# A change to a kernel

A Trainium2 kernel in raw Bass. Each change is traced through the code before it is run; then its result is given, and at the end why.

## The inputs

From the reference program:

~~~python
kernel_name = 'mk_gnn_preln_d1_gnn_r64_739004'
_drawn_inputs = setup_inputs
def setup_inputs(seed: int=0):
    np.random.seed(seed)
    _w = jnp.asarray
    def _rec_inputs():
        import jax
        import jax.numpy as jnp
        _gk = jax.random.key(seed)
        x = -0.000202 + 1 * jax.random.normal(jax.random.fold_in(_gk, 1), (100000, 128), jnp.float32)
        _s = jax.random.randint(jax.random.fold_in(_gk, 2), (25000,), 0, 100000, jnp.int32)
        _d = jax.random.randint(jax.random.fold_in(_gk, 3), (25000,), 0, 100000, jnp.int32)
        _loop = jnp.arange(100000, dtype=jnp.int32)
        src = jnp.concatenate([_s, _d, _loop])
        dst = jnp.concatenate([_d, _s, _loop])
        _o = jnp.argsort(dst, stable=True)
        src = src[_o]
        dst = dst[_o]
        return (x, src, dst)
    x, src, dst = _rec_inputs()
    def _L0_gnn_setup():
        import jax, jax.numpy as jnp
        import numpy as np
        N_NODES = 50000
        N_EDGES = 12500
        D_IN, D_HID, D_OUT = (128, 256, 128)
        key = jax.random.key(seed)
        ks = jax.random.split(key, 12)
        s = lambda k, fi, fo: jax.random.normal(k, (fi, fo), jnp.float32) * (1.0 / np.sqrt(fi))
        return {'features': jax.random.normal(ks[0], (N_NODES, D_IN), jnp.float32), 'ws0': s(ks[1], D_IN, D_HID), 'wn0': s(ks[2], D_IN, D_HID), 'b0': jnp.zeros((D_HID,), jnp.float32), 'ws1': s(ks[3], D_HID, D_HID), 'wn1': s(ks[4], D_HID, D_HID), 'b1': jnp.zeros((D_HID,), jnp.float32), 'ws2': s(ks[5], D_HID, D_OUT), 'wn2': s(ks[6], D_HID, D_OUT), 'b2': jnp.zeros((D_OUT,), jnp.float32), 'src': jax.random.randint(ks[7], (N_EDGES,), 0, N_NODES, jnp.int32), 'dst': jax.random.randint(ks[8], (N_EDGES,), 0, N_NODES, jnp.int32)}
    _L0_gnn_all = _L0_gnn_setup()
    _L0_gnn_in = {k: v for k, v in _L0_gnn_all.items() if k in ('ws0', 'wn0', 'b0', 'ws1', 'wn1', 'b1', 'ws2', 'wn2', 'b2')}
    del _L0_gnn_all
    return {'x': x, 'src': src, 'dst': dst, 'L0_gnn_ws0': _L0_gnn_in['ws0'], 'L0_gnn_wn0': _L0_gnn_in['wn0'], 'L0_gnn_b0': _L0_gnn_in['b0'], 'L0_gnn_ws1': _L0_gnn_in['ws1'], 'L0_gnn_wn1': _L0_gnn_in['wn1'], 'L0_gnn_b1': _L0_gnn_in['b1'], 'L0_gnn_ws2': _L0_gnn_in['ws2'], 'L0_gnn_wn2': _L0_gnn_in['wn2'], 'L0_gnn_b2': _L0_gnn_in['b2']}
def setup_inputs(seed=0):
    import zlib
    import numpy as np
    out = dict(_drawn_inputs(seed))
    spreads = {'L0_gnn_b0': (0.0, 0.1), 'L0_gnn_b1': (0.0, 0.1), 'L0_gnn_b2': (0.0, 0.1)}
    factors = {}
    for name, (base, spread) in spreads.items():
        noise = np.random.default_rng([zlib.crc32(name.encode()), seed]).standard_normal(out[name].shape)
        drawn = base * np.exp(spread * noise) if base else spread * noise
        out[name] = jnp.asarray(drawn.astype(out[name].dtype))
    for name, factor in factors.items():
        out[name] = (out[name] * factor).astype(out[name].dtype)
    return out
~~~

## The kernel

This version passes the check below. Parts that the changes do not touch are left out, as marked.

~~~python
import concourse.bass as bass
from concourse import mybir
from contextlib import ExitStack
FP32 = mybir.dt.float32
FP32R = mybir.dt.float32r
I32 = mybir.dt.int32
ALU = mybir.AluOpType
ACT = mybir.ActivationFunctionType
AX = mybir.AxisListType
P = 128
N_NODES = 100000
N_EDGES = 150000
D = 128
H = 256
PAIR = 2 * P
SLOTS = 4
PAIRS = -(-N_NODES // (PAIR * SLOTS)) * SLOTS
NODE_TILES = 2 * PAIRS
SHARED = 2
CHUNKS = 9
ACT_CHUNKS = 5
TRIPLES = -(-NODE_TILES // (3 * SLOTS)) * SLOTS
TP = -(-3 * TRIPLES // CHUNKS)
TILES = CHUNKS * TP
N_ROWS = NODE_TILES * P
N_PAD = 3 * TRIPLES * P
GROUP = 4 * P
GROUPS = N_ROWS // GROUP
ROW = 60
ROWS = N_EDGES // ROW
WIN = 300
SHARED_FROM = SHARED * TRIPLES
SHARED_CHUNK = SHARED_FROM // TP
SHARED_CHUNKS = CHUNKS - SHARED_CHUNK
EP = 125
EW = N_EDGES // EP
SENTINEL = 1 << 20
EPS = 1e-5
ROUNDS = 14
SLOT_ROWS = P
CHUNK_USES = TP // (2 * SLOTS)
ROUND_TURNS = ROUNDS // 3 + 1
TURN_ROUNDS = 3 * ROUND_TURNS
ROUND_USES = 2 * ROUND_TURNS
L1_SPLIT = 1
LAYER_MEM = 16200
GE_MEM = 2700
class Step:
    def __init__(self, use, slot, total, looped, slots):
        self.use, self.slot, self.total, self.looped, self.slots = use, slot, total, looped, slots
        self.n = use * slots + slot if not looped or slot else use * slots
        self.half = slot % 2
    def back(self, lag):
        at = self.slot - lag
        rounds = at // self.slots
        return Step(self.use + rounds if rounds else self.use, at % self.slots, self.total, self.looped, self.slots)
    def live(self):
        return self.looped or 0 <= self.n < self.total
    def has(self, earlier):
        return self.looped or self.n >= earlier
def peeled(step, first, last, total, slots=SLOTS):
    for n in range(first, last):
        step(Step(n // slots, n % slots, total, False, slots))
def looped(eng, step, first_use, last_use, total, slots=SLOTS):
    with eng.Fori(first_use, last_use) as i:
        for slot in range(slots):
            step(Step(i, slot, total, True, slots))
def pipeline(eng, step, total, lag, rounds=2, slots=SLOTS):
    assert lag < rounds * slots and total % slots == 0
    peeled(step, 0, rounds * slots, total, slots)
    looped(eng, step, rounds, total // slots, total, slots)
    peeled(step, total, total + lag, total, slots)
def build(nc, x, src, dst, dst_starts, windows, ws0, wn0, b0, ws1, wn1, b1, ws2, wn2, b2, out):
    p_dram = nc.dram_tensor("p_rows", [N_ROWS, H], FP32).ap()
    q_dram = nc.dram_tensor("q_rows", [N_ROWS, H], FP32).ap()
    z_dram = nc.dram_tensor("z_rows", [N_ROWS, D], FP32).ap()
    h0_sums = nc.dram_tensor("h0_sums", [N_ROWS, D], FP32).ap()
    p_sums = nc.dram_tensor("p_sums", [N_ROWS, H], FP32).ap()
    z_sums = nc.dram_tensor("z_sums", [N_ROWS, D], FP32).ap()
    y_dram = nc.dram_tensor("y_rows", [N_PAD, D], FP32).ap()
    degree_dram = nc.dram_tensor("general_degrees", [N_ROWS, 1], FP32).ap()
    src_flat = src.rearrange("(p w) -> p w", w=EW)
    dst_flat = dst.rearrange("(p w) -> p w", w=EW)
    with ExitStack() as ctx:
        def sb(name, shape, dt=FP32):
            return ctx.enter_context(nc.sbuf_tensor(name, shape, dt))
        def sem(name):
            return ctx.enter_context(nc.semaphore(name))
        def sems(name, n=SLOTS):
            return [sem(f"{name}{i}") for i in range(n)]
# ... lines 91 to 94 left out
        ident = sb("ident", [P, P])
        ones = sb("ones", [P, P])
        eps_col = sb("eps_col", [P, 1])
        minus_ones = sb("minus_ones", [P, 4])
# ... lines 99 to 113 left out
        def part(a, b):
            at = taken[0]
            taken[0] += a * b
            assert taken[0] <= LAYER_MEM
            return layer_mem[:, at:at + a * b].rearrange("p (a b) -> p a b", a=a)
        weights = layer_mem[:, 0:8 * H].rearrange("p (k n) -> p k n", k=8)
        dst_all = sb("dst_all", [EP, EW], I32)
        dst_next = sb("dst_next", [EP - 1, 2], I32)
        WIDE = CHUNKS * WIN
        def wide_part(i):
            return layer_mem[0:TP, i * WIDE:(i + 1) * WIDE].rearrange("p (c w) -> p c w", c=CHUNKS)
# ... lines 125 to 149 left out
        triple_node = sb("triple_node", [P, TRIPLES * 2 * SHARED])
        spare = [win_mem[:, 1712 + i * SHARED_FROM:1712 + (i + 1) * SHARED_FROM] for i in range(4)]
        shared_t, shared_empty = (t.bitcast(FP32) for t in spare[0:2])
        shared_i, merged_i = spare[2:4]
        best_now = [sb(f"best_now{i}", [TP, 8]) for i in range(3)]
        edge_count = sb("edge_count", [TP, CHUNKS])
        over = sb("over", [TP, CHUNKS + 2 * SHARED_CHUNKS])
        faults = sb("faults", [P, 8])
        fault_sum = sb("fault_sum", [P, 1])
        loaded_rows = [sb(f"loaded_rows{i}", [P, 2 * H]) for i in range(SLOTS)]
        stored_rows = [sb(f"stored_rows{i}", [P, 2 * H]) for i in range(SLOTS)]
        raw = [t[:, :].rearrange("p (j f) -> p j f", j=4) for t in loaded_rows]
        stats = [sb(f"stats{i}", [P, 4, 6]) for i in range(2)]
        moments = [sb(f"moments{i}", [P, 4, 2]) for i in range(2)]
        std = [sb(f"std{i}", [P, 4]) for i in range(2)]
        rstd = [sb(f"rstd{i}", [P, 4]) for i in range(2)]
        shift = [sb(f"shift{i}", [P, 4]) for i in range(2)]
        minus_mean = [sb(f"minus_mean{i}", [P, 4]) for i in range(2)]
        h_own = [sb(f"h_own{i}", [P, 2, D]) for i in range(2)]
        h_nbr = [sb(f"h_nbr{i}", [P, 2, D + 2]) for i in range(2)]
        own = [t[:, :].rearrange("p (j f) -> p j f", j=2) for t in loaded_rows]
        nbr = [part(2, H) for i in range(SLOTS)]
        nbr_hi = [sb(f"nbr_hi{i}", [P, L1_SPLIT, H], FP32R) for i in range(2)]
        nbr_lo = [sb(f"nbr_lo{i}", [P, L1_SPLIT, H], FP32R) for i in range(2)]
        gather_at = [sb(f"gather_at{i}", [P, SHARED], I32) for i in range(SLOTS)]
        select = [sb(f"select{i}", [P, 2, P], FP32R) for i in range(2)]
# ... lines 176 to 200 left out
        ge_taken = [0]
        def ge_part(rows, width):
            at = ge_taken[0]
            ge_taken[0] += width
            assert ge_taken[0] <= GE_MEM
            return wf_key_mem[0:rows, at:at + width]
        zero_rows = ge_part(P, 4 * H)
        ge_dst_b = ge_part(EP, EP)
# ... lines 209 to 228 left out
        ps_agg, ps_turn = (ctx.enter_context(nc.psum_tensor(f"ps_{k}", [P, 512], FP32)) for k in ("agg", "turn"))
        ps_hid = [ctx.enter_context(nc.psum_tensor(f"ps_hid{i}", [P, 512], FP32)) for i in range(2)]
        ps_out = [ctx.enter_context(nc.psum_tensor(f"ps_out{i}", [P, 1024], FP32)) for i in range(2)]
        row_sums = [ps_agg[:, :], ps_turn[:, :], ps_hid[0][:, :], ps_hid[1][:, :]]
        l1_turn = [ps_out[0][:, i * 512:(i + 1) * 512] for i in range(2)]
        l1_out = [ps_out[1][:, i * 512:(i + 1) * 512] for i in range(2)]
# ... lines 235 to 253 left out
        class Layer:
            def __init__(self, n):
# ... lines 256 to 263 left out
                self.stored = sems(f"stored_{n}_")
                if n == 1:
                    self.nbr_hi_ready = sem("nbr_hi_ready")
                    self.nbr_split = sem("nbr_split")
                if n < 2:
                    self.agg_ready = sem(f"agg_ready_{n}")
                    self.turned = sem(f"turned_{n}")
                    self.hi_ready = sem(f"turned_hi_ready_{n}")
                    self.lo_ready = sem(f"turned_lo_ready_{n}")
                    self.dense_done = sem(f"dense_done_{n}")
                if n == 0:
                    self.stats_done = sem("stats_done")
                    self.moments_ready = sem("moments_ready")
                    self.mean_turned = sem("mean_turned")
                    self.std_ready = sem("std_ready")
                    self.rstd_ready = sem("rstd_ready")
                    self.shift_ready = sem("shift_ready")
                    self.normed = sem("normed")
                    self.own_added = sem("own_added")
                    self.degree_done = sem("degree_done")
                    self.recip_done = sem("inv_degree_done")
                    self.scale_ready = sem("scale_ready")
                    self.hid_done = sem("hid_done")
                    self.h1_made = sem("h1_made")
                    self.h1_hi_ready = sem("h1_hi_ready")
# ... lines 289 to 300 left out
        L0, L1, L2 = Layer(0), Layer(1), Layer(2)
# ... lines 302 to 311 left out
        def pair_rows(table, s):
            return table[bass.ds(s.n * PAIR, PAIR), :].rearrange("(j p) f -> p j f", p=P)
        def triple_rows(table, s):
            return table.rearrange("(j r) f -> r j f", j=3)[bass.ds(s.n * P, P), :, :]
        def all_stored(eng, stored, per_slot):
            for one in stored:
                eng.wait_ge(one, per_slot * 16)
        SLOT_USES = PAIRS // SLOTS
        TRIPLE_USES = TRIPLES // SLOTS
        CHUNK_ORDER = [c for one in zip(range(ACT_CHUNKS, CHUNKS), range(ACT_CHUNKS)) for c in one]
        CHUNK_ORDER += [c for c in range(CHUNKS) if c not in CHUNK_ORDER]
        GENERAL = [(x, h0_sums, D), (p_dram, p_sums, H), (z_dram, z_sums, D)]
        ZERO_ROWS = 4 * P
        def chunk_uses(c):
            return c * CHUNK_USES, min((c + 1) * CHUNK_USES, SLOT_USES)
        def run_uses(eng, step, first, last, peel):
            split = min(max(first, peel), last)
            peeled(step, first * SLOTS, split * SLOTS, PAIRS)
            if split < last:
                looped(eng, step, split, last, PAIRS)
        block = ctx.enter_context(nc.Block())
        @block.sync
        def _(sp):
# ... lines 335 to 354 left out
            def general(pass_no):
                table, sums, width = GENERAL[pass_no]
                with sp.If(sp.value_load(general_flag[0:1, 0:1], min_val=0, max_val=1) != 0):
# ... lines 358 to 373 left out
                    if pass_no > 0:
                        rows, added = [None, (q_dram, p_sums), (y_dram, z_sums)][pass_no]
                        sp.wait_ge(ge_put[pass_no], 16 * EW)
                        with sp.Fori(0, NODE_TILES) as i:
                            tile_rows = bass.ds(i * P, P)
                            sp.dma_start(ge_tile[:, 0:width], rows[tile_rows, :]).then_inc(ge_tile_loaded, 16)
                            sp.dma_start(ge_tile[:, H:H + width], added[tile_rows, :]).then_inc(ge_tile_loaded, 16)
                            sp.wait_ge(ge_tile_made, i + (before + 1))
                            sp.sem_inc(sp_may_load, 1)
                            sp.dma_start(rows[tile_rows, :], ge_tile[:, 0:width]).then_inc(ge_tile_stored, 16)
                            sp.wait_ge(ge_tile_stored, i * 16 + (before * 16 + 16))
                            sp.sem_inc(sp_may_load, 1)
# ... lines 386 to 390 left out
            def load_own(layer, table, width, s, freed):
                if not s.live():
                    return
                if s.has(SLOTS):
                    sp.wait_ge(freed, s.back(SLOTS).n + 1)
                    sp.sem_inc(sp_may_load, 1)
                sp.dma_start(own[s.slot][:, :, 0:width], pair_rows(table, s)).then_inc(layer.own_loaded[s.slot], 16)
            def layer0_transfers(s):
                if s.live():
                    if s.has(SLOTS):
                        sp.wait_ge(L0.normed, s.back(SLOTS).n + 1)
                        sp.sem_inc(sp_may_load, 1)
                    sp.dma_start(raw[s.slot][:, 0:2, :], pair_rows(x, s)).then_inc(L0.own_loaded[s.slot], 16)
                t = s.back(9)
                if t.live():
                    sp.wait_ge(L0.rows_ready, t.n + 1)
                    sp.sem_inc(sp_may_load, 1)
                    sp.dma_start(pair_rows(p_dram, t), p_out[t.slot][:, :, :]).then_inc(L0.stored[t.slot], 16)
                    sp.dma_start(pair_rows(q_dram, t), q_out[t.slot][:, :, :]).then_inc(L0.stored[t.slot], 16)
# ... lines 410 to 414 left out
            def layer1_transfers(s):
                load_own(L1, q_dram, H, s, L1.agg_ready)
                t = s.back(8)
                if t.live():
                    sp.wait_ge(L1.rows_ready, t.n + 1)
                    sp.sem_inc(sp_may_load, 1)
                    sp.dma_start(pair_rows(z_dram, t), z_out[t.slot][:, :, :]).then_inc(L1.stored[t.slot], 16)
                    sp.dma_start(pair_rows(y_dram, t), y_out[t.slot][:, :, :]).then_inc(L1.stored[t.slot], 16)
# ... lines 423 to 425 left out
            def layer2_loads(s):
                if s.live():
                    if s.has(SLOTS):
                        sp.wait_ge(L2.y_added, s.back(SLOTS).n + 1)
                        sp.wait_ge(L2.x_added, s.back(SLOTS).n + 1)
                        sp.sem_inc(sp_may_load, 1)
                    sp.dma_start(triple_own[s.slot], triple_rows(y_dram, s)).then_inc(L2.own_loaded[s.slot], 16)
                    sp.dma_start(triple_x[s.slot], triple_rows(x, s)).then_inc(L2.x_loaded[s.slot], 16)
# ... lines 434 to 437 left out
        def _(pool):
# ... lines 439 to 442 left out
            for q in range(SLOTS):
                pool.memset(raw[q][:, 2:4, :], 0.0).then_inc(nbr_cleared, 1)
            for q in range(2):
                pool.memset(h_nbr[q][:, :, D:D + 2], 1.0).then_inc(nbr_cleared, 1)
# ... lines 447 to 492 left out
            def general(pass_no):
                with pool.If(pool.value_load(general_flag[0:1, 0:1], min_val=0, max_val=1) != 0):
                    general_sums(pass_no)
            def layer0_gathers(table, rows, by_chunk):
                def step(first):
                    if first.live():
                        if first.has(SLOTS):
                            pool.wait_ge(L0.gathered[first.slot], first.use * 32)
                        pool.tensor_copy(gather_at[first.slot][:, 0:2], slot_index[:, bass.ds(first.n * 2, 2)]
                                         ).then_inc(L0.index_copied, 1)
                    s = first.back(1)
                    if s.live():
                        if s.has(SLOTS):
                            pool.wait_ge(L0.normed, s.back(SLOTS).n + 1)
                        pool.wait_ge(L0.index_copied, s.n + 1)
                        pool.sem_inc(pool_may_go, 1)
                        for j in range(2):
                            pool.indirect_dma_start(raw[s.slot][0:rows, 2 + j, :], None, table,
                                                    bass.IndirectOffsetOnAxis(gather_at[s.slot][0:rows, j:j + 1], axis=0),
                                                    bounds_check=last_row, oob_is_err=False
                                                    ).then_inc(L0.gathered[s.slot], 16)
                    t, u = first.back(2), first.back(3)
                    if t.live():
                        pool.wait_ge(L0.moments_ready, t.n + 1)
                        pool.tensor_tensor(minus_mean[t.half][:, :], moments[t.half][:, :, 0], minus_ones[:, :], ALU.mult
                                           ).then_inc(L0.mean_turned, 1)
                        pool.wait_ge(L0.mean_turned, t.n + 1)
                        pool.wait_ge(L0.rstd_ready, t.n + 1)
                        if t.has(2):
                            pool.wait_ge(L0.normed, t.back(2).n + 1)
                        pool.tensor_tensor(shift[t.half][:, :], minus_mean[t.half][:, :], rstd[t.half][:, :], ALU.mult
                                           ).then_inc(L0.shift_ready, 1)
                    if u.live():
                        two = bass.ds(u.n * 2, 2)
                        pool.wait_ge(L0.recip_done, u.n + 1)
                        pool.tensor_tensor(self_scale[:, two], inv_degree[:, two], fast[:, :].to_broadcast([P, 2]),
                                           ALU.mult).then_inc(L0.scale_ready, 1)
                if not by_chunk:
                    pipeline(pool, step, PAIRS, 3)
# ... lines 532 to 536 left out
            def gathers(layer, table, rows_in, freed, width):
                def gather(s):
                    if s.has(SLOTS):
                        pool.wait_ge(freed, s.back(SLOTS).n + 1)
                    pool.wait_ge(layer.index_copied, s.n + 1)
                    pool.sem_inc(pool_may_go, 1)
                    for j in range(2):
                        pool.indirect_dma_start(rows_in[s.slot][0:SLOT_ROWS, j, 0:width], None, table,
                                                bass.IndirectOffsetOnAxis(gather_at[s.slot][0:SLOT_ROWS, j:j + 1], axis=0),
                                                bounds_check=last_row, oob_is_err=False
                                                ).then_inc(layer.gathered[s.slot], 16)
                pipeline(pool, gather, PAIRS, 0)
            def triple_gathers(s):
                if s.has(SLOTS):
                    pool.wait_ge(L2.summed, s.back(SLOTS).n + 1)
                pool.wait_ge(L2.index_copied, s.n + 1)
                pool.sem_inc(pool_may_go, 1)
                for j in range(SHARED):
                    pool.indirect_dma_start(triple_rows_in[s.slot][:, j, :], None, z_dram,
                                            bass.IndirectOffsetOnAxis(gather_at[s.slot][:, j:j + 1], axis=0),
                                            bounds_check=last_row, oob_is_err=False
                                            ).then_inc(L2.gathered[s.slot], 16)
# ... lines 559 to 575 left out
        def _(act):
            act.wait_ge(const_made, 1)
            act.activation(ge_alone[:, :], eps_col[:, :], ACT.Sign)
            act.wait_ge(starts_loaded, 16)
            for c in range(ACT_CHUNKS):
                if c:
                    act.wait_ge(counted, c)
                act.activation(scratch_act, starts_b, ACT.Sign, scale=-1.0, bias=from_first[:, c:c + 1],
                               accum_out=below[:, c:c + 1]).then_inc(counted, 1)
            act.wait_ge(w_loaded, 16 * 7)
# ... lines 586 to 589 left out
            for c in range(CHUNKS):
                act.activation(wf_apart[:, c, :], win_dst[:, c, :], ACT.Abs, bias=from_middle[:, c:c + 1]
                               ).then_inc(ranked, 1)
            for c in range(CHUNKS):
                act.activation(wf_rank[:, c, :], win_dst[:, c, :], ACT.Identity, bias=tile_base[:, c:c + 1]
                               ).then_inc(ranked, 1)
            act.wait_ge(loops_found, 1)
# ... lines 597 to 601 left out
            def flagged():
                return act.value_load(general_flag[0:1, 0:1], min_val=0, max_val=1) != 0
            def nbr_hi_part(layer, s, tiles, width):
                if not s.live():
                    return
                act.wait_ge(layer.gathered[s.slot], (s.use + 1) * 32)
                if s.has(2):
                    act.wait_ge(layer.summed, s.back(2).n + 1)
                act.activation(nbr_hi[s.half][:, 0:tiles, 0:width], nbr[s.slot][:, 0:tiles, 0:width], ACT.Copy
                               ).then_inc(layer.nbr_hi_ready, 1)
            def layer0(general):
                def step(first):
                    t = first.back(3)
                    if t.live():
                        act.wait_ge(L0.recip_done, t.n + 1)
                        act.wait_ge(L0.own_added, t.n + 1)
                        for j in range(2):
                            last = act.activation(agg[t.half][:, j, 0:D], agg[t.half][:, j, 0:D], ACT.Copy,
                                                  scale=inv_degree[:, bass.ds(t.n * 2 + j, 1)])
                        last.then_inc(L0.agg_ready, 1)
                    t = first.back(1)
                    if t.live():
                        act.wait_ge(L0.moments_ready, t.n + 1)
                        act.activation(std[t.half][:, :], moments[t.half][:, :, 1], ACT.Sqrt, bias=eps_col[:, :]
                                       ).then_inc(L0.std_ready, 1)
                    t = first.back(4)
                    if t.live():
                        act.wait_ge(L0.hid_done, t.n + 1)
                        if t.has(2):
                            act.wait_ge(L0.h1_lo_ready, t.back(2).n + 1)
                        for m in range(2):
                            last = act.activation(h1[t.half][:, m, :], ps_hid[t.half][:, m * PAIR:(m + 1) * PAIR],
                                                  ACT.Relu, bias=b0_col[:, m:m + 1])
                        last.then_inc(L0.h1_made, 1)
                    t = first.back(3)
                    if t.live():
                        act.wait_ge(L0.turned, t.n + 1)
                        if t.has(2):
                            act.wait_ge(L0.hid_done, t.back(2).n + 1)
                        act.activation(cat_hi[t.half][:, :, :], ps_turn[:, :].rearrange("p (k n) -> p k n", k=2),
                                       ACT.Copy).then_inc(L0.hi_ready, 1)
                    t = first.back(4)
                    if t.live():
                        act.wait_ge(L0.h1_made, t.n + 1)
                        if t.has(2):
                            act.wait_ge(L0.dense_done, t.back(2).n + 1)
                        act.activation(hid_hi[t.half][:, :, :], h1[t.half][:, :, :], ACT.Copy
                                       ).then_inc(L0.h1_hi_ready, 1)
                    t = first.back(1)
                    if t.live():
                        act.wait_ge(L0.shift_ready, t.n + 1)
                        if t.has(2):
                            act.wait_ge(L0.summed, t.back(2).n + 1)
                            act.wait_ge(L0.turned, t.back(2).n + 1)
                        for j in range(4):
                            rows = h_own[t.half][:, j, :] if j < 2 else h_nbr[t.half][:, j - 2, 0:D]
                            if general and j >= 2:
                                last = act.activation(rows, raw[t.slot][:, j, :], ACT.Copy)
                            else:
                                last = act.activation(rows, raw[t.slot][:, j, :], ACT.Relu,
                                                      bias=shift[t.half][:, j:j + 1], scale=rstd[t.half][:, j:j + 1])
                        last.then_inc(L0.normed, 1)
                return step
            act.wait_ge(nbr_cleared, SLOTS + 3)
            act.wait_ge(flag_set, 1)
            with act.If(flagged()):
                with act.Fori(0, EW) as i:
                    act.wait_ge(ge_var_ready, i + 1)
                    act.activation(ge_std[:, :], ge_moments[:, 1:2], ACT.Sqrt, bias=eps_col[0:EP, :]
                                   ).then_inc(ge_std_ready, 1)
                pipeline(act, layer0(True), PAIRS, 4)
# ... lines 673 to 675 left out
            def layer1(first):
# ... lines 677 to 684 left out
                if first.live():
# ... lines 686 to 688 left out
                    act.activation(select[first.half][:, :, :], distance[first.half][:, :, :], ACT.Relu, scale=-1.0,
                                   bias=ones[:, 0:1]).then_inc(L1.selected, 1)
                t = first.back(5)
                if t.live():
# ... lines 693 to 706 left out
            def layer2(s):
                if s.live():
# ... lines 709 to 717 left out
                    act.activation(triple_select[s.half][:, :, :], triple_distance[s.half][:, :, :], ACT.Relu,
                                   scale=-1.0, bias=ones[:, 0:1]).then_inc(L2.selected, 1)
                u = s.back(3)
                if u.live():
# ... lines 722 to 725 left out
        def _(dve):
# ... lines 727 to 740 left out
            def own_step(ins):
                done[0] += 1
                ins.then_inc(prep, 1)
                dve.wait_ge(prep, done[0])
# ... lines 745 to 817 left out
            def read_strips(c):
                dve.wait_ge(keys_turned, c + 1)
                own_step(dve.tensor_copy(keys_t[:, c * TP:(c + 1) * TP], strips[0]))
                if c >= SHARED_CHUNK:
                    shared_column_turned(c, 0).then_inc(strips_read, 1)
            def read_last_strip(c):
                dve.wait_ge(shared_turned, c - SHARED_CHUNK + 1)
                shared_column_turned(c, 1).then_inc(shared_read, 1)
            def chunk_tables(c):
                tiles = slice(c * TP, (c + 1) * TP)
                dve.tensor_scalar(empty_t[:, tiles], keys_t[:, tiles], 0.0, -float(SENTINEL), op0=ALU.is_equal,
                                  op1=ALU.mult)
                own_step(dve.tensor_scalar(key_i[:, tiles], keys_t[:, tiles], -1.0, None, op0=ALU.add))
                dve.tensor_scalar(slot_index[:, tiles], key_i[:, tiles], 7, None, op0=ALU.logical_shift_right)
                own_step(dve.tensor_scalar(node_i[:, tiles], key_i[:, tiles], P - 1, None, op0=ALU.bitwise_and))
                dve.tensor_tensor(slot_node[:, tiles], node_i[:, tiles], empty_t[:, tiles], ALU.add
                                  ).then_inc(tables_made, 1)
                dve.wait_ge(tables_made, c + 1)
            read_strips(0)
            chunk_tables(0)
            def rounds_ahead(c):
                return ROUNDS + (c - 1) * TURN_ROUNDS
            def round_of(c, h):
                def count(turn):
                    return turn * 3 + h
                def find():
                    dve.max(best_now[h][:, :], wf_key[:, c, :]).then_inc(keys_ready, 1)
                def take(turn):
                    n = count(turn)
                    dve.wait_ge(keys_ready, n + rounds_ahead(c) + 1)
                    dve.tensor_copy(keys[:, c, bass.ds(n * 8, 8)], best_now[h][:, :]).then_inc(keys_put, 1)
                    dve.match_replace(wf_key[:, c, :], best_now[h][:, :], wf_key[:, c, :], 0.0).then_inc(keys_taken, 1)
                def taken(turn):
                    n = count(turn)
                    dve.wait_ge(keys_taken, n + rounds_ahead(c) + 1)
                    dve.wait_ge(keys_put, n + rounds_ahead(c) - ROUNDS + 1)
                return find, take, taken
            def shared_columns(c):
                dve.wait_ge(keys_put, TURN_ROUNDS * c)
                for j in range(SHARED):
                    ranks = len(range(j, P, SHARED))
                    last = dve.tensor_copy(shared_keys[:, j * SHARED_CHUNKS + c - SHARED_CHUNK, P - ranks:P][:, ::-1],
                                           keys[:, c, j::SHARED])
                last.then_inc(shared_made, 1)
            def shared_column_turned(c, j):
                at = j * TRIPLES + (c - SHARED_CHUNK) * TP
                return dve.tensor_copy(shared_t[:, at:at + TP], strips[1 - j])
            n_own = SHARED_FROM
            blocks = triple_node[:, :].rearrange("p (s b) -> p b s", b=2 * SHARED)
            def merge_keys():
                dve.wait_ge(shared_read, SHARED_CHUNKS)
                own_step(dve.tensor_tensor(keys_t[:, 0:n_own], keys_t[:, 0:n_own], shared_t[:, :], ALU.add))
            def integer_keys():
                dve.tensor_scalar(merged_i[:, :], keys_t[:, 0:n_own], -1.0, None, op0=ALU.add)
                own_step(dve.tensor_scalar(shared_i[:, :], shared_t[:, :], -1.0, None, op0=ALU.add))
            def triple_indices():
                dve.tensor_scalar(shared_empty[:, :], shared_t[:, :], 0.0, -float(SENTINEL), op0=ALU.is_equal,
                                  op1=ALU.mult)
                own_step(dve.tensor_scalar(triple_index[:, :].rearrange("p (s j) -> p j s", j=SHARED),
                                           merged_i[:, :].rearrange("p (j s) -> p j s", j=SHARED), 7, None,
                                           op0=ALU.logical_shift_right))
            def own_blocks():
                own_step(dve.tensor_scalar(shared_i[:, :], shared_i[:, :], P - 1, None, op0=ALU.bitwise_and))
                own_step(dve.tensor_copy(blocks[:, 0:SHARED, :],
                                         slot_node[:, 0:n_own].rearrange("p (j s) -> p j s", j=SHARED)))
            def shared_blocks():
                own_step(dve.tensor_tensor(blocks[:, SHARED:2 * SHARED, :],
                                           shared_i[:, :].rearrange("p (j s) -> p j s", j=SHARED),
                                           shared_empty[:, :].rearrange("p (j s) -> p j s", j=SHARED), ALU.add))
            def general(pass_no):
                table, sums, width = GENERAL[pass_no]
                with dve.If(dve.value_load(general_flag[0:1, 0:1], min_val=0, max_val=1) != 0):
# ... lines 890 to 900 left out
                        def mine(ins):
                            own[0] += 1
                            ins.then_inc(ge_dve, 1)
                            dve.wait_ge(ge_dve, i * steps + (taken + own[0]))
# ... lines 905 to 940 left out
                    if pass_no > 0:
                        with dve.Fori(0, NODE_TILES) as i:
# ... lines 943 to 946 left out
                            if pass_no == 1:
# ... lines 948 to 951 left out
                                made = dve.scalar_tensor_tensor(ge_tile[:, 0:width], b1_rows[:, :], ge_alone[:, :],
                                                                ge_tile[:, 0:width], op0=ALU.mult, op1=ALU.add)
                            made.then_inc(ge_tile_made, 1)
                        dve.wait_ge(ge_tile_made, before + NODE_TILES)
# ... lines 956 to 958 left out
                    if with_degree:
# ... lines 960 to 963 left out
                        dve.tensor_scalar(base_degree[:, 0:NODE_TILES], ge_base[:, :], 1.0, None, op0=ALU.max)
                        dve.tensor_scalar(slot_node[:, 0:NODE_TILES], ge_base[:, :], 0.0, iota_col[:, :], op0=ALU.mult,
                                          op1=ALU.add).then_inc(ge_nodes_set, 1)
                        dve.wait_ge(ge_nodes_set, 3)
            def copies_index(s):
                if not s.live():
                    return
                if s.has(SLOTS):
                    dve.wait_ge(L1.gathered[s.slot], s.use * 32)
                dve.tensor_copy(gather_at[s.slot][:, 0:2], slot_index[:, bass.ds(s.n * 2, 2)]
                                ).then_inc(L1.index_copied, 1)
            def nbr_lo_part(layer, s, tiles, width):
                if not s.live():
                    return
                dve.wait_ge(layer.nbr_hi_ready, s.n + 1)
                if s.has(2):
                    dve.wait_ge(layer.summed, s.back(2).n + 1)
                dve.tensor_tensor(nbr_lo[s.half][:, 0:tiles, 0:width], nbr[s.slot][:, 0:tiles, 0:width],
                                  nbr_hi[s.half][:, 0:tiles, 0:width].bitcast(FP32), ALU.subtract
                                  ).then_inc(layer.nbr_split, 1)
            def means(layer, s, width, added):
                dve.wait_ge(layer.summed, s.n + 1)
                if s.has(2):
                    dve.wait_ge(layer.turned, s.back(2).n + 1)
                for j in range(2):
                    last = dve.scalar_tensor_tensor(agg[s.half][:, j, 0:width],
                                                    row_sums[s.slot][:, j * H:j * H + width],
                                                    inv_degree[:, bass.ds(s.n * 2 + j, 1)],
                                                    added[:, j, 0:width], op0=ALU.mult, op1=ALU.add)
                last.then_inc(layer.agg_ready, 1)
            general(0)
            def layer0(first, with_sums=None):
                t = first.back(1)
                if t.live():
                    dve.wait_ge(L0.own_loaded[t.slot], (t.use + 1) * 16)
                    dve.wait_ge(L0.gathered[t.slot], (t.use + 1) * 32)
                    for j in range(4):
                        last = dve.bn_stats(stats[t.half][:, j, :], raw[t.slot][:, j, :])
                    last.then_inc(L0.stats_done, 1)
                v = first.back(5)
                if v.live():
                    dve.wait_ge(L0.h1_hi_ready, v.n + 1)
                    if v.has(2):
                        dve.wait_ge(L0.dense_done, v.back(2).n + 1)
                    dve.tensor_tensor(hid_lo[v.half][:, :, :], h1[v.half][:, :, :],
                                      hid_hi[v.half][:, :, :].bitcast(FP32), ALU.subtract).then_inc(L0.h1_lo_ready, 1)
                if t.live():
                    if t.has(2):
                        dve.wait_ge(L0.shift_ready, t.back(2).n + 1)
                        dve.wait_ge(L0.summed, t.back(2).n + 1)
                    dve.wait_ge(L0.stats_done, t.n + 1)
                    wide = [P, 2, P]
                    dve.tensor_tensor(select[t.half][:, :, :],
                                      iota_row[:, :].rearrange("p (a n) -> p a n", a=1).to_broadcast(wide),
                                      slot_node[:, bass.ds(t.n * 2, 2)].rearrange("p (j a) -> p j a", a=1)
                                      .to_broadcast(wide), ALU.is_equal).then_inc(L0.selected, 1)
                    for j in range(4):
                        last = dve.bn_aggr(moments[t.half][:, j, :], stats[t.half][:, j, :])
                    last.then_inc(L0.moments_ready, 1)
                t = first.back(6)
                if t.live():
                    dve.wait_ge(L0.dense_done, t.n + 1)
                    if t.has(SLOTS):
                        dve.wait_ge(L0.stored[t.slot], t.use * 32)
                    dve.tensor_tensor(p_out[t.slot][:, :, :],
                                      ps_out[t.half][:, :].rearrange("p (j f) -> p j f", j=2)[:, :, 0:H],
                                      b1_rows[:, :].rearrange("p (a f) -> p a f", a=1).to_broadcast([P, 2, H]),
                                      ALU.add).then_inc(L0.p_ready, 1)
                u = first.back(1)
                if u.live():
                    dve.wait_ge(L0.std_ready, u.n + 1)
                    if u.has(2):
                        dve.wait_ge(L0.normed, u.back(2).n + 1)
                    dve.reciprocal(rstd[u.half][:, :], std[u.half][:, :]).then_inc(L0.rstd_ready, 1)
                s = first.back(2)
                if s.live():
# ... lines 1040 to 1042 left out
                    two = bass.ds(s.n * 2, 2)
                    rows = ps_agg[:, :].rearrange("p (j f) -> p j f", j=2)
                    if with_sums:
                        with_sums()
                    dve.scalar_tensor_tensor(degree[s.half][:, :], rows[:, :, D], fast[:, :], base_degree[:, two],
                                             op0=ALU.mult, op1=ALU.add).then_inc(L0.degree_done, 1)
                    dve.scalar_tensor_tensor(agg[s.half][:, :, 0:D], h_own[s.half][:, :, :], fast[:, :],
                                             rows[:, :, 0:D], op0=ALU.mult, op1=ALU.add).then_inc(L0.own_added, 1)
                    dve.wait_ge(L0.degree_done, s.n + 1)
                    dve.reciprocal(inv_degree[:, two], degree[s.half][:, :]).then_inc(L0.recip_done, 1)
                if t.live():
                    dve.wait_ge(L0.p_ready, t.n + 1)
                    dve.wait_ge(L0.scale_ready, t.n + 1)
                    for j in range(2):
                        last = dve.scalar_tensor_tensor(q_out[t.slot][:, j, :], p_out[t.slot][:, j, :],
                                                        self_scale[:, bass.ds(t.n * 2 + j, 1)],
                                                        ps_out[t.half][:, j * 2 * H + H:(j + 1) * 2 * H],
                                                        op0=ALU.mult, op1=ALU.add)
                    last.then_inc(L0.rows_ready, 1)
                t = first.back(3)
                if t.live():
                    dve.wait_ge(L0.hi_ready, t.n + 1)
                    if t.has(2):
                        dve.wait_ge(L0.hid_done, t.back(2).n + 1)
                    dve.tensor_tensor(cat_lo[t.half][:, :, :], ps_turn[:, :].rearrange("p (k n) -> p k n", k=2),
                                      cat_hi[t.half][:, :, :].bitcast(FP32), ALU.subtract).then_inc(L0.lo_ready, 1)
            dve.wait_ge(nbr_cleared, SLOTS + 3)
            dve.wait_ge(bias_loaded, 32)
            FIND_AT, TAKE_AT = (0, 3, 6), (1, 4, 7)
# ... lines 1072 to 1185 left out
        def _(pe):
# ... lines 1187 to 1205 left out
            def turn_shared(c):
                pe.wait_ge(strips_read, c - SHARED_CHUNK + 1)
                nc.tensor.matmul(strips[0], shared_keys[:, SHARED_CHUNKS + c - SHARED_CHUNK, :], ident[0:TP, 0:TP],
                                 is_transpose=True, start=True, stop=True).then_inc(shared_turned, 1)
            turn_chunk(0)
            def general(pass_no):
                table, sums, width = GENERAL[pass_no]
                with pe.If(pe.value_load(general_flag[0:1, 0:1], min_val=0, max_val=1) != 0):
# ... lines 1214 to 1216 left out
                    with pe.Fori(0, EW) as i:
# ... lines 1218 to 1222 left out
                        if pass_no == 0:
                            pe.wait_ge(ge_msg_ready, i + 1)
                        nc.tensor.matmul(ps_hid[0][0:EP, 0:width], ge_same[:, :], ge_msg[:, 0:width],
                                         start=True, stop=True).then_inc(ge_summed, 1)
                    pe.wait_ge(ge_new_ready, first + EW)
# ... lines 1228 to 1231 left out
            def product(o, pairs):
                terms = [t for (a_hi, a_lo), (b_hi, b_lo) in pairs
                         for t in ((a_hi, b_hi), (a_hi, b_lo), (a_lo, b_hi))]
                for n, (a, b) in enumerate(terms):
                    ins = nc.tensor.matmul(o, a, b, start=n == 0, stop=n == len(terms) - 1)
                return ins
            def layer0(s, ahead_of_sums=None):
# ... lines 1239 to 1250 left out
                if t.live():
# ... lines 1252 to 1258 left out
                    for j in range(2):
                        last = nc.tensor.matmul(ps_agg[:, j * H:j * H + D + 2], select[t.half][:, j, :].bitcast(FP32),
                                                h_nbr[t.half][:, j, :], start=True, stop=True)
                    last.then_inc(L0.summed, 1)
                t = s.back(3)
                if t.live():
                    pe.wait_ge(L0.agg_ready, t.n + 1)
                    if t.has(1):
                        pe.wait_ge(L0.lo_ready, t.back(1).n + 1)
                    for j in range(2):
                        for k, rows in enumerate((h_own[t.half], agg[t.half])):
                            at = k * PAIR + j * P
                            last = nc.tensor.matmul(ps_turn[:, at:at + P], rows[:, j, 0:D], ident[:, :],
                                                    is_transpose=True, start=True, stop=True)
                    last.then_inc(L0.turned, 1)
                t = s.back(5)
                if t.live():
                    pe.wait_ge(L0.h1_lo_ready, t.n + 1)
                    if t.has(2):
                        pe.wait_ge(L0.rows_ready, t.back(2).n + 1)
                    for j in range(2):
                        nodes = slice(j * P, (j + 1) * P)
                        last = product(ps_out[t.half][:, j * 2 * H:(j + 1) * 2 * H], [
                            ((hid_hi[t.half][:, m, nodes], hid_lo[t.half][:, m, nodes]),
                             tuple(w[:, W1 + 2 * m:W1 + 2 * m + 2, :].rearrange("p t n -> p (t n)") for w in (w_hi, w_lo)))
                            for m in range(2)])
                    last.then_inc(L0.dense_done, 1)
            def layer0_by_chunk():
                for k in range(CHUNKS):
# ... lines 1288 to 1292 left out
                    run_uses(pe, layer0, first, first + ROUND_USES, 2)
                    at = (first + ROUND_USES) * SLOTS
                    peeled(layer0, at, at + 1, PAIRS)
                    peeled(lambda s: layer0(s, lambda: turn_chunk(c)), at + 1, at + 2, PAIRS)
                    peeled(layer0, at + 2, at + 3, PAIRS)
                    if c >= SHARED_CHUNK:
                        peeled(lambda s: layer0(s, lambda: turn_shared(c)), at + 3, at + SLOTS, PAIRS)
                    else:
                        peeled(layer0, at + 3, at + SLOTS, PAIRS)
                    run_uses(pe, layer0, first + ROUND_USES + 1, last, 2)
                peeled(layer0, PAIRS, PAIRS + 5, PAIRS)
# ... lines 1304 to 1308 left out
            def layer1(s):
                if s.live():
# ... lines 1311 to 1315 left out
                    for j in range(2):
                        o = row_sums[s.slot][:, j * H:(j + 1) * H]
                        if j < L1_SPLIT:
                            nc.tensor.matmul(o, select[s.half][:, j, :], nbr_hi[s.half][:, j, :], start=True, stop=False)
                            last = nc.tensor.matmul(o, select[s.half][:, j, :], nbr_lo[s.half][:, j, :],
                                                    start=False, stop=True)
# ... lines 1322 to 1364 left out
INPUTS = ["x", "src", "dst", "dst_starts", "windows", "L0_gnn_ws0", "L0_gnn_wn0", "L0_gnn_b0", "L0_gnn_ws1", "L0_gnn_wn1", "L0_gnn_b1",
          "L0_gnn_ws2", "L0_gnn_wn2", "L0_gnn_b2"]
def kernel(**inputs):
# ... lines 1368 to 1372 left out
    for name in INPUTS:
# ... lines 1374 to 1390 left out
        args.append(nc.dram_tensor(f"in_{name}", a.shape, mybir.dt.from_np(a.dtype), kind="ExternalInput").ap())
    out = nc.dram_tensor("out_rows", (N_PAD, D), FP32, kind="ExternalOutput").ap()
# ... lines 1393 to 1396 left out
~~~

## The check

Each version is built for the chip and then run in the instruction-level simulator with its race detector on. The run must end, and the outputs must be finite and agree with the reference within bounds. A version can fail by a data race, a semaphore race, a deadlock, NaN or inf, wrong values, a read of memory that it has not written, or a refusal by the build. The simulator fills memory that was never written with NaN and refuses most reads of bytes that still belong to an earlier tile. The race detector takes semaphore waits and drains, with what follows from them, as order. Queue order serves between TensorE's matmuls and transposes, except in the row-tile case below; on another engine it does not order a compute instruction's write after an earlier compute instruction's read, whatever the distance. It also counts as data races, when nothing orders them, two engines on one PSUM bank and 32-partition quadrant, reads included; two matmuls from different row tiles of one tiling mode into one bank and quadrant; and two Pool instructions in which different Q7 cores both read or both write the same 16 partitions, the cores being counted from each operand's start partition. A wait on an engine's compute instruction covers its earlier compute instructions. Most reads of SBUF or PSUM bytes last written under another tensor's name are refused, padding included.

## Change 1, to the kernel above

~~~diff
--- before.py
+++ after.py
@@ -1268,7 +1268,7 @@
                     for j in range(2):
                         for k, rows in enumerate((h_own[t.half], agg[t.half])):
                             at = k * PAIR + j * P
-                            last = nc.tensor.matmul(ps_turn[:, at:at + P], rows[:, j, 0:D], ident[:, :],
+                            last = nc.tensor.matmul(ps_turn[:, at:at + P], rows[:, j, 0:D].bitcast(FP32R), ident[:, :].bitcast(FP32R),
                                                     is_transpose=True, start=True, stop=True)
                     last.then_inc(L0.turned, 1)
                 t = s.back(5)
~~~

### Trace

1. The diff has one hunk, in PE `layer0`, stage `s.back(3)`. In the transpose matmul into `ps_turn[:, at:at + P]`, the data operand `rows[:, j, 0:D]` (`h_own` or `agg`) and `ident[:, :]` both gain `.bitcast(FP32R)`. Output, flags, loops and the `L0.turned` increment are unchanged.

2. Do shape or size change? FP32 and FP32R are both 4-byte types here: the kernel bitcasts `select` (FP32R) to FP32 with the same indices. `rows[:, j, 0:D]` stays [128, 128] and `ident` [128, 128]. The columns `at = k * PAIR + j * P` for (j,k) = (0,0), (0,1), (1,0), (1,1) are 0, 256, 128, 384. The last ends at 512, which is 2048 bytes, exactly one bank. No index moves.

3. Does ordering change? Take pair t.n = 0. The PE waits `L0.agg_ready` at 1, and `has(1)` is false. Four transposes issue and the last increments `turned` to 1. For t.n = 5 the waits are `agg_ready` at 6 and `lo_ready` at 5. DVE's `cat_lo` read of pair 4 comes after `hi_ready` for pair 4, so ACT's read is finished too. For the last pair, t.n = PAIRS-1, the waits are PAIRS and PAIRS-1. The increments remain one per pair, so no semaphore value is altered.

4. Are the source bytes ready? `h_own` is written by ACT before `normed`. `agg` is written by DVE (`own_added`) and then scaled in place by ACT, which increments `agg_ready` on the last instruction. ACT waits `own_added` first. `agg_ready` at t.n+1 also covers ACT's earlier `normed` work. The bitcast names the same tensors, so no unwritten bytes or foreign tile is read. Race, deadlock and NaN have no new source here.

5. Do the `has_written` bits matter? Each of the four transposes has start=True and overwrites its own 128 columns, with nothing accumulating afterwards. Clearing the bank's bits leaves data intact, so all four blocks survive, whatever operand type is used.

6. Is the output type legal? The Trainium skill's PSUM page says a transpose writes the input dtype uncast. The input is now float32r, while `ps_turn` is `psum_tensor(..., [P, 512], FP32)` and its slice has no bitcast. Before the edit all three operands were FP32. Now in and out differ by declared type, though not by width. A builder check of equality between the two would stop here; the skill does not say whether float32r counts as float32 for this rule.

7. Is the input type legal? FP32R names data rounded for the fast matmul path. Elsewhere each visible FP32R matmul operand is in a tensor declared FP32R and written under that type: `nbr_hi` by `act.activation(..., ACT.Copy)`, `nbr_lo` by a subtract, `select` by `is_equal` or Relu. When such a tensor is read as full FP32, it is bitcast to FP32, never the opposite. Here `h_own`, `agg` and `ident` are plain `sb(...)` or plainly FP32-used tensors: ACT writes `h_own` through `rows = h_own[t.half][:, j, :]` with no FP32R view, and `ident` comes from `sb("ident", [P, P])`. `agg`'s declaration is left out, but its writers show no bitcast. So unrounded producers feed an FP32R matmul. A verifier requiring rounding by the producer would refuse it at build. The skill does not state such a check.

8. If it did build, would values survive? The transposed block feeds `cat_hi` (Copy of `ps_turn`) and `cat_lo = ps_turn - cat_hi`. If the transpose is a bit move, both are as before. If FP32R rounded the data on the way, `cat_lo` would become almost zero and the three-term product would lose its correction. That error would be about the size of one FP32R rounding, finite, and its standing against the bounds is not determinable from the printed lines. This path is secondary to the build.

9. Weighing: waits, addresses and liveness all close, through `agg_ready` and `lo_ready`. What remains open is operand legality, with two separate grounds: a float32r input against an FP32 transpose output, and FP32R reads of `h_own`, `agg` and `ident` whose visible writers round nothing. Either would be met at build, before any simulated value. The forecast is a refusal by the build; a clean pass by bit-exact transposition is the main alternative, and wrong values come behind it.

Verdict before the run: the build refuses it (chance of passing: 23 in 100).

### Result

The version was refused by the build.

~~~text
AssertionError: transpose output must match lhsT dtype out.dtype=float32 lhsT.dtype=float32r
  line 1305, in _: pipeline(pe, layer0, PAIRS, 5)
  line 70, in pipeline: peeled(step, 0, rounds * slots, total, slots)
  line 63, in peeled: step(Step(n // slots, n % slots, total, False, slots))
  line 1271, in layer0: last = nc.tensor.matmul(ps_turn[:, at:at + P], rows[:, j, 0:D].bitcast(FP32R), ident[:, :].bitcast(FP32R),
~~~

## Trying a fix

Step 6 found this fault: `out.dtype=float32` belongs to the `ps_turn[:, at:at + P]` slice, and `lhsT.dtype=float32r` to `rows[:, j, 0:D].bitcast(FP32R)` at line 1271. A repair has to give the output slice the same type while keeping both converted inputs.

~~~diff
--- before.py
+++ after.py
@@ -1269,5 +1269,5 @@
                         for k, rows in enumerate((h_own[t.half], agg[t.half])):
                             at = k * PAIR + j * P
-                            last = nc.tensor.matmul(ps_turn[:, at:at + P], rows[:, j, 0:D].bitcast(FP32R), ident[:, :].bitcast(FP32R),
+                            last = nc.tensor.matmul(ps_turn[:, at:at + P].bitcast(FP32R), rows[:, j, 0:D].bitcast(FP32R), ident[:, :].bitcast(FP32R),
                                                     is_transpose=True, start=True, stop=True)
                     last.then_inc(L0.turned, 1)
~~~

Output and `lhsT` both become float32r, so the assertion holds. The view keeps the four-byte width, the 512 columns and every wait; ACT and DVE still read `ps_turn` as FP32. Two risks remain: a later build rule may want the writers of `h_own`, `agg` and `ident` to round to FP32R, and the transpose may itself round the data. A transpose that moves bits unchanged is the likelier outcome. Chance of passing: 70 in 100.

The patched version was refused by the build.

~~~text
DOES NOT COMPILE: [INTERNAL_ERROR] [NCC_INLA001] Unhandled exception with message: === BIR verification failed ===
Reason: Instruction output is consumed by FP32r matmult I-15692 but is not rounded to FP32r
Instruction: I-4155
Opcode: TensorScalarPtr
Instruction Source: (TensorScalarPtr: I-4155)Source Kernel "kernel:"File "kernel.py",line 738
Output index: 0
Argument AP:
Access Pattern: [[128,128],[1,128]]
Offset: 0
Memory Location: {ident}@SB<0,17600>(128x512)#Internal DebugInfo: <ident||[128, 128]>
~~~

### A second try, on top of the first

The first patch cured the type mismatch; it hid the fault that step 7 describes. The verifier names `ident`, a [128, 128] operand of FP32r matmult I-15692 that TensorScalarPtr I-4155, source line 738 (left out), wrote unrounded. `h_own` and `agg` have the same slip: their printed writers on ACT and DVE produce FP32. Rounding them in place would empty `cat_lo` of its correction. A repair has to supply rounded operands without losing the low part. `ident_r` holds an exact rounded identity. ACT rounds each source into `nbr_hi`, DVE subtracts into `nbr_lo`, and both FP32R parts are multiplied by `ident_r` and accumulated in FP32. The product form is needed because a transpose overwrites instead of adding.

~~~diff
--- before.py
+++ after.py
@@ -172,4 +172,6 @@
         nbr_hi = [sb(f"nbr_hi{i}", [P, L1_SPLIT, H], FP32R) for i in range(2)]
         nbr_lo = [sb(f"nbr_lo{i}", [P, L1_SPLIT, H], FP32R) for i in range(2)]
+        ident_r = sb("ident_r", [P, P], FP32R)
+        turn_hi, turn_lo = ([t[:, 0, :].rearrange("p (j f) -> p j f", j=2) for t in one] for one in (nbr_hi, nbr_lo))
         gather_at = [sb(f"gather_at{i}", [P, SHARED], I32) for i in range(SLOTS)]
         select = [sb(f"select{i}", [P, 2, P], FP32R) for i in range(2)]
@@ -287,4 +289,6 @@
                     self.h1_made = sem("h1_made")
                     self.h1_hi_ready = sem("h1_hi_ready")
+                    self.rows_hi_ready = sem("rows_hi_ready_0")
+                    self.rows_lo_ready = sem("rows_lo_ready_0")
                     self.h1_lo_ready = sem("h1_lo_ready")
                     self.p_ready = sem("p_ready")
@@ -620,4 +624,9 @@
                                                   scale=inv_degree[:, bass.ds(t.n * 2 + j, 1)])
                         last.then_inc(L0.agg_ready, 1)
+                        act.wait_ge(L0.agg_ready, t.n + 1)
+                        if t.has(1):
+                            act.wait_ge(L0.turned, t.back(1).n + 1)
+                        act.activation(turn_hi[0], h_own[t.half][:, :, :], ACT.Copy)
+                        act.activation(turn_hi[1], agg[t.half][:, :, 0:D], ACT.Copy).then_inc(L0.rows_hi_ready, 1)
                     t = first.back(1)
                     if t.live():
@@ -1062,4 +1071,10 @@
                 t = first.back(3)
                 if t.live():
+                    dve.wait_ge(L0.rows_hi_ready, t.n + 1)
+                    if t.has(1):
+                        dve.wait_ge(L0.turned, t.back(1).n + 1)
+                    dve.tensor_tensor(turn_lo[0], h_own[t.half][:, :, :], turn_hi[0].bitcast(FP32), ALU.subtract)
+                    dve.tensor_tensor(turn_lo[1], agg[t.half][:, :, 0:D], turn_hi[1].bitcast(FP32), ALU.subtract
+                                      ).then_inc(L0.rows_lo_ready, 1)
                     dve.wait_ge(L0.hi_ready, t.n + 1)
                     if t.has(2):
@@ -1069,4 +1084,5 @@
             dve.wait_ge(nbr_cleared, SLOTS + 3)
             dve.wait_ge(bias_loaded, 32)
+            dve.tensor_copy(ident_r[:, :], ident[:, :])
             FIND_AT, TAKE_AT = (0, 3, 6), (1, 4, 7)
             def layer0_by_chunk():
@@ -1263,12 +1279,14 @@
                 t = s.back(3)
                 if t.live():
-                    pe.wait_ge(L0.agg_ready, t.n + 1)
+                    pe.wait_ge(L0.rows_lo_ready, t.n + 1)
                     if t.has(1):
                         pe.wait_ge(L0.lo_ready, t.back(1).n + 1)
                     for j in range(2):
-                        for k, rows in enumerate((h_own[t.half], agg[t.half])):
+                        for k in range(2):
                             at = k * PAIR + j * P
-                            last = nc.tensor.matmul(ps_turn[:, at:at + P].bitcast(FP32R), rows[:, j, 0:D].bitcast(FP32R), ident[:, :].bitcast(FP32R),
-                                                    is_transpose=True, start=True, stop=True)
+                            nc.tensor.matmul(ps_turn[:, at:at + P], turn_hi[k][:, j, :], ident_r[:, :],
+                                             start=True, stop=False)
+                            last = nc.tensor.matmul(ps_turn[:, at:at + P], turn_lo[k][:, j, :], ident_r[:, :],
+                                                    start=False, stop=True)
                     last.then_inc(L0.turned, 1)
                 t = s.back(5)
~~~

Each FP32R operand now has a rounding writer, and high plus low keeps nearly all bits of each source. The single buffers are reused only after `turned` for the previous pair. DVE forms the low part before it waits for `hi_ready`, so no cycle appears. Risks: SBUF space for the 512 bytes per partition of `ident_r`, two more semaphores, and likely but unseen idleness of `nbr_hi` and `nbr_lo` in layer 0 and waits in the left-out lines. Chance of passing: 57 in 100.

The patched version passed the check.

The pass confirms the patched version as a whole; it was not run on a chip. The patch cures the fault for the check and keeps FP32R operands, but gives up transpose mode, doubles the matmuls and adds waits on `turned` for the previous pair. "The product form is needed because a transpose overwrites" is unsupported: the Trainium skill's PSUM page says that of a transpose of 1- or 2-byte elements, and these operands have 4 bytes. That `agg` was unrounded rested on its left-out declaration.

## Why change 1 failed

Two build rules decide the case. The builder requires a transpose's output to have the dtype of its `lhsT`; the Trainium skill's PSUM page says something close, that transposes write the input dtype uncast. Behind it stands the verifier's rule, as its message puts it, that an instruction output consumed by an FP32r matmul must be rounded to FP32r. A `.bitcast(FP32R)` renames the bytes and rounds nothing, so matching the output type met the first rule and left the second.

Before the change the data, the identity and the output were all float32 at these transposes. Equal dtypes held there, and the rounding rule did not apply.

On a chip. The build refuses this version, so no program exists and nothing reaches a chip.

The trace in hindsight. The forecast was right. Step 6 decided the first refusal, and the message settles its open doubt: float32r does not count as float32 for this rule. Step 7's second ground was confirmed for `ident` once the output type matched. For `h_own` and `agg` no message came, and the `agg` part rested on a left-out declaration. Steps 2 and 3 hold: the columns 0, 256, 128 and 384 end at 512, which is 2048 bytes, and the wait values for t.n = 5 are 6 and 5. Step 8's question, whether an FP32R transpose rounds on the way, was not run: the patched version forms the block by products of high and low parts instead.

To carry over. When a change bitcasts the operands of a PE transpose to FP32R, compare the new dtype with that of the PSUM output by name and not only by width, and then check that the writer of each operand, the identity included, rounds to FP32R, since a bitcast does not. The second check is due for any FP32R matmul, transpose or not.
